# Ordering of the Vector engine's score pipeline in the edge phases that run in "neg" mode

A Trainium2 kernel in raw Bass, reviewed for correctness before it was run.

## The reference

~~~python
import numpy as np
import jax
import jax.numpy as jnp
def _softmax(x, axis=-1):
    return jax.nn.softmax(x, axis=axis)
def _gelu(x):
    return jax.nn.gelu(x, approximate=True)
def _silu(x):
    return jax.nn.silu(x)
def _sigmoid(x):
    return jax.nn.sigmoid(x)
def _layernorm(x, axis=-1, eps=1e-05):
    m = jnp.mean(x, axis=axis, keepdims=True)
    v = jnp.var(x, axis=axis, keepdims=True)
    return (x - m) / jnp.sqrt(v + eps)
def _scatter_add(tgt, idx, src, axis=0):
    return tgt.at[idx].add(src)
def _segment_sum(src, seg, n):
    return jax.ops.segment_sum(src, seg, n)
kernel_name = 'mk_gnn_resnorm_d4_gnn_r8_ddeac1'
def setup_inputs(seed: int=0):
    np.random.seed(seed)
    _w = jnp.asarray
    def _rec_inputs():
        import jax
        import jax.numpy as jnp
        _gk = jax.random.key(seed)
        x = -0.0003713 + 1 * jax.random.normal(jax.random.fold_in(_gk, 1), (6250, 256), jnp.float32)
        src = jax.random.randint(jax.random.fold_in(_gk, 2), (100000,), 0, 6250, jnp.int32)
        dst = jax.random.randint(jax.random.fold_in(_gk, 3), (100000,), 0, 6250, jnp.int32)
        _o = jnp.argsort(dst, stable=True)
        src = src[_o]
        dst = dst[_o]
        return (x, src, dst)
    x, src, dst = _rec_inputs()
    def _L0_gnn_setup():
        import jax, jax.numpy as jnp
        import numpy as np
        N, E, FIN, H, FO = (6250, 100000, 256, 8, 32)
        key = jax.random.key(seed)
        ks = jax.random.split(key, 7)
        node_features = jax.random.normal(ks[0], (N, FIN), dtype=jnp.float32)
        edge_index = jax.random.randint(ks[1], (2, E), 0, N, dtype=jnp.int32).astype(jnp.int64)
        Wp = jax.random.normal(ks[2], (H * FO, FIN), dtype=jnp.float32) * (1.0 / np.sqrt(FIN))
        a_src = jax.random.normal(ks[3], (1, H, FO), dtype=jnp.float32) * 0.1
        a_trg = jax.random.normal(ks[4], (1, H, FO), dtype=jnp.float32) * 0.1
        Wskip = jax.random.normal(ks[5], (H * FO, FIN), dtype=jnp.float32) * (1.0 / np.sqrt(FIN))
        bias = jnp.zeros((H * FO,), dtype=jnp.float32)
        return {'node_features': node_features, 'edge_index': edge_index, 'Wp': Wp, 'a_src': a_src, 'a_trg': a_trg, 'Wskip': Wskip, 'bias': bias}
    _L0_gnn_all = _L0_gnn_setup()
    _L0_gnn_in = {k: v for k, v in _L0_gnn_all.items() if k in ('Wp', 'a_src', 'a_trg', 'Wskip', 'bias')}
    del _L0_gnn_all
    def _L1_gnn_setup():
        import jax, jax.numpy as jnp
        import numpy as np
        N_NODES = 6250
        LN_EPS = 1e-05
        def _sage_conv(x, src, dst, W_l, b_l, W_r):
            msg_sum = jax.ops.segment_sum(x[src], dst, num_segments=N_NODES)
            cnt = jax.ops.segment_sum(jnp.ones((src.shape[0],), x.dtype), dst, num_segments=N_NODES)
            mean = msg_sum / jnp.maximum(cnt, 1.0)[:, None]
            return mean @ W_l + b_l + x @ W_r
        def _layer_norm(x, g, b):
            mu = jnp.mean(x, axis=-1, keepdims=True)
            var = jnp.mean(jnp.square(x - mu), axis=-1, keepdims=True)
            return (x - mu) * jax.lax.rsqrt(var + LN_EPS) * g + b
        key = jax.random.key(seed)
        ks = jax.random.split(key, 6)
        d_in, d_hid, d_out = (256, 256, 256)
        E = 100000
        s = lambda d: 1.0 / np.sqrt(d)
        return {'x': jax.random.normal(ks[0], (N_NODES, d_in), jnp.float32), 'edge_index': jax.random.randint(ks[1], (2, E), 0, N_NODES, jnp.int64), 'W_l1': jax.random.normal(ks[2], (d_in, d_hid), jnp.float32) * s(d_in), 'b_l1': jnp.zeros((d_hid,), jnp.float32), 'W_r1': jax.random.normal(ks[3], (d_in, d_hid), jnp.float32) * s(d_in), 'ln1_g': jnp.ones((d_hid,), jnp.float32), 'ln1_b': jnp.zeros((d_hid,), jnp.float32), 'W_l2': jax.random.normal(ks[4], (d_hid, d_out), jnp.float32) * s(d_hid), 'b_l2': jnp.zeros((d_out,), jnp.float32), 'W_r2': jax.random.normal(ks[5], (d_hid, d_out), jnp.float32) * s(d_hid), 'ln2_g': jnp.ones((d_out,), jnp.float32), 'ln2_b': jnp.zeros((d_out,), jnp.float32)}
    _L1_gnn_all = _L1_gnn_setup()
    _L1_gnn_in = {k: v for k, v in _L1_gnn_all.items() if k in ('W_l1', 'b_l1', 'W_r1', 'ln1_g', 'ln1_b', 'W_l2', 'b_l2', 'W_r2', 'ln2_g', 'ln2_b')}
    del _L1_gnn_all
    def _L2_gnn_setup():
        import jax, jax.numpy as jnp
        import numpy as np
        ALPHA = 0.2
        LN_EPS = 1e-05
        def _gat_layer(x, src, dst, W, b, a, g, beta, N, concat):
            h = x @ W.T + b
            d = W.shape[0]
            s_src = h @ a[:d]
            s_dst = h @ a[d:]
            score = s_src[src] + s_dst[dst]
            e = jnp.exp(-jax.nn.leaky_relu(score, ALPHA))
            h_prime = jax.ops.segment_sum(e[:, None] * h[dst], src, num_segments=N)
            mu = jnp.mean(h_prime, axis=-1, keepdims=True)
            var = jnp.var(h_prime, axis=-1, keepdims=True)
            h_prime = (h_prime - mu) * jax.lax.rsqrt(var + LN_EPS) * g + beta
            return jax.nn.elu(h_prime) if concat else h_prime
        key = jax.random.key(seed)
        ks = jax.random.split(key, 13)
        N, E, F, D, H = (6250, 100000, 256, 64, 8)
        S = 0.02
        inp = {'embeds': jax.random.normal(ks[0], (N, F), dtype=jnp.float32), 'W_heads': jax.random.normal(ks[1], (H, D, F), dtype=jnp.float32) * S, 'b_heads': jax.random.normal(ks[2], (H, D), dtype=jnp.float32) * S, 'a_heads': jax.random.normal(ks[3], (H, 2 * D), dtype=jnp.float32) * S, 'g_heads': jnp.ones((H, D), dtype=jnp.float32), 'beta_heads': jnp.zeros((H, D), dtype=jnp.float32), 'W_out': jax.random.normal(ks[4], (F, D * H), dtype=jnp.float32) * S, 'b_out': jax.random.normal(ks[5], (F,), dtype=jnp.float32) * S, 'a_out': jax.random.normal(ks[6], (2 * F,), dtype=jnp.float32) * S, 'g_out': jnp.ones((F,), dtype=jnp.float32), 'beta_out': jnp.zeros((F,), dtype=jnp.float32), 'edge_index': jax.random.randint(ks[7], (2, E), 0, N, dtype=jnp.int32)}
        return inp
    _L2_gnn_all = _L2_gnn_setup()
    _L2_gnn_in = {k: v for k, v in _L2_gnn_all.items() if k in ('W_heads', 'b_heads', 'a_heads', 'g_heads', 'beta_heads', 'W_out', 'b_out', 'a_out', 'g_out', 'beta_out')}
    del _L2_gnn_all
    def _L3_gnn_setup():
        import jax, jax.numpy as jnp
        import numpy as np
        N = 6250
        E = 100000
        H = 256
        HEADS = 4
        OUT = H // HEADS
        NEG_SLOPE = 0.2
        EPS = 1e-05
        key = jax.random.key(seed)
        ks = jax.random.split(key, 6)
        s = 1.0 / np.sqrt(H)
        x = jax.random.normal(ks[0], (N, H), dtype=jnp.float32)
        edge_index = jax.random.randint(ks[1], (2, E), 0, N, dtype=jnp.int32)
        W = jax.random.normal(ks[2], (H, HEADS * OUT), dtype=jnp.float32) * s
        att_src = jax.random.normal(ks[3], (HEADS, OUT), dtype=jnp.float32) * s
        att_dst = jax.random.normal(ks[4], (HEADS, OUT), dtype=jnp.float32) * s
        bias = jnp.zeros((H,), dtype=jnp.float32)
        gamma = jnp.ones((H,), dtype=jnp.float32)
        beta = jnp.zeros((H,), dtype=jnp.float32)
        return {'x': x, 'edge_index': edge_index, 'W': W, 'att_src': att_src, 'att_dst': att_dst, 'bias': bias, 'gamma': gamma, 'beta': beta}
    _L3_gnn_all = _L3_gnn_setup()
    _L3_gnn_in = {k: v for k, v in _L3_gnn_all.items() if k in ('W', 'att_src', 'att_dst', 'bias', 'gamma', 'beta')}
    del _L3_gnn_all
    return {'x': x, 'src': src, 'dst': dst, 'L0_gnn_Wp': _L0_gnn_in['Wp'], 'L0_gnn_a_src': _L0_gnn_in['a_src'], 'L0_gnn_a_trg': _L0_gnn_in['a_trg'], 'L0_gnn_Wskip': _L0_gnn_in['Wskip'], 'L0_gnn_bias': _L0_gnn_in['bias'], 'L1_gnn_W_l1': _L1_gnn_in['W_l1'], 'L1_gnn_b_l1': _L1_gnn_in['b_l1'], 'L1_gnn_W_r1': _L1_gnn_in['W_r1'], 'L1_gnn_ln1_g': _L1_gnn_in['ln1_g'], 'L1_gnn_ln1_b': _L1_gnn_in['ln1_b'], 'L1_gnn_W_l2': _L1_gnn_in['W_l2'], 'L1_gnn_b_l2': _L1_gnn_in['b_l2'], 'L1_gnn_W_r2': _L1_gnn_in['W_r2'], 'L1_gnn_ln2_g': _L1_gnn_in['ln2_g'], 'L1_gnn_ln2_b': _L1_gnn_in['ln2_b'], 'L2_gnn_W_heads': _L2_gnn_in['W_heads'], 'L2_gnn_b_heads': _L2_gnn_in['b_heads'], 'L2_gnn_a_heads': _L2_gnn_in['a_heads'], 'L2_gnn_g_heads': _L2_gnn_in['g_heads'], 'L2_gnn_beta_heads': _L2_gnn_in['beta_heads'], 'L2_gnn_W_out': _L2_gnn_in['W_out'], 'L2_gnn_b_out': _L2_gnn_in['b_out'], 'L2_gnn_a_out': _L2_gnn_in['a_out'], 'L2_gnn_g_out': _L2_gnn_in['g_out'], 'L2_gnn_beta_out': _L2_gnn_in['beta_out'], 'L3_gnn_W': _L3_gnn_in['W'], 'L3_gnn_att_src': _L3_gnn_in['att_src'], 'L3_gnn_att_dst': _L3_gnn_in['att_dst'], 'L3_gnn_bias': _L3_gnn_in['bias'], 'L3_gnn_gamma': _L3_gnn_in['gamma'], 'L3_gnn_beta': _L3_gnn_in['beta']}
def reference(x, src, dst, L0_gnn_Wp, L0_gnn_a_src, L0_gnn_a_trg, L0_gnn_Wskip, L0_gnn_bias, L1_gnn_W_l1, L1_gnn_b_l1, L1_gnn_W_r1, L1_gnn_ln1_g, L1_gnn_ln1_b, L1_gnn_W_l2, L1_gnn_b_l2, L1_gnn_W_r2, L1_gnn_ln2_g, L1_gnn_ln2_b, L2_gnn_W_heads, L2_gnn_b_heads, L2_gnn_a_heads, L2_gnn_g_heads, L2_gnn_beta_heads, L2_gnn_W_out, L2_gnn_b_out, L2_gnn_a_out, L2_gnn_g_out, L2_gnn_beta_out, L3_gnn_W, L3_gnn_att_src, L3_gnn_att_dst, L3_gnn_bias, L3_gnn_gamma, L3_gnn_beta):
    import jax
    import jax.numpy as jnp
    def _L0_gnn_ref(node_features, edge_index, Wp, a_src, a_trg, Wskip, bias):
        import jax, jax.numpy as jnp
        import numpy as np
        N, E, FIN, H, FO = (6250, 100000, 256, 8, 32)
        x = node_features
        src, trg = (edge_index[0], edge_index[1])
        proj = (x @ Wp.T).reshape(-1, H, FO)
        scores_src = jnp.sum(proj * a_src, axis=-1)
        scores_trg = jnp.sum(proj * a_trg, axis=-1)
        s = scores_src[src] + scores_trg[trg]
        s = jax.nn.leaky_relu(s, negative_slope=0.2)
        s = s - jnp.max(s)
        exp_s = jnp.exp(s)
        denom = jax.ops.segment_sum(exp_s, trg, num_segments=N)
        attn = exp_s / (denom[trg] + 1e-16)
        weighted = proj[src] * attn[:, :, None]
        out = jax.ops.segment_sum(weighted, trg, num_segments=N)
        out = out + (x @ Wskip.T).reshape(-1, H, FO)
        out = out.reshape(-1, H * FO) + bias
        return jax.nn.elu(out)
    def _L1_gnn_ref(x, edge_index, W_l1, b_l1, W_r1, ln1_g, ln1_b, W_l2, b_l2, W_r2, ln2_g, ln2_b):
        import jax, jax.numpy as jnp
        import numpy as np
        N_NODES = 6250
        LN_EPS = 1e-05
        def _sage_conv(x, src, dst, W_l, b_l, W_r):
            msg_sum = jax.ops.segment_sum(x[src], dst, num_segments=N_NODES)
            cnt = jax.ops.segment_sum(jnp.ones((src.shape[0],), x.dtype), dst, num_segments=N_NODES)
            mean = msg_sum / jnp.maximum(cnt, 1.0)[:, None]
            return mean @ W_l + b_l + x @ W_r
        def _layer_norm(x, g, b):
            mu = jnp.mean(x, axis=-1, keepdims=True)
            var = jnp.mean(jnp.square(x - mu), axis=-1, keepdims=True)
            return (x - mu) * jax.lax.rsqrt(var + LN_EPS) * g + b
        src, dst = (edge_index[0], edge_index[1])
        h = _sage_conv(x, src, dst, W_l1, b_l1, W_r1)
        h = jax.nn.relu(_layer_norm(h, ln1_g, ln1_b))
        h = _sage_conv(h, src, dst, W_l2, b_l2, W_r2)
        h = jax.nn.relu(_layer_norm(h, ln2_g, ln2_b))
        return h
    def _L2_gnn_ref(embeds, W_heads, b_heads, a_heads, g_heads, beta_heads, W_out, b_out, a_out, g_out, beta_out, edge_index):
        import jax, jax.numpy as jnp
        import numpy as np
        ALPHA = 0.2
        LN_EPS = 1e-05
        def _gat_layer(x, src, dst, W, b, a, g, beta, N, concat):
            h = x @ W.T + b
            d = W.shape[0]
            s_src = h @ a[:d]
            s_dst = h @ a[d:]
            score = s_src[src] + s_dst[dst]
            e = jnp.exp(-jax.nn.leaky_relu(score, ALPHA))
            h_prime = jax.ops.segment_sum(e[:, None] * h[dst], src, num_segments=N)
            mu = jnp.mean(h_prime, axis=-1, keepdims=True)
            var = jnp.var(h_prime, axis=-1, keepdims=True)
            h_prime = (h_prime - mu) * jax.lax.rsqrt(var + LN_EPS) * g + beta
            return jax.nn.elu(h_prime) if concat else h_prime
        N = embeds.shape[0]
        src, dst = (edge_index[0], edge_index[1])
        H = W_heads.shape[0]
        heads = [_gat_layer(embeds, src, dst, W_heads[i], b_heads[i], a_heads[i], g_heads[i], beta_heads[i], N, concat=True) for i in range(H)]
        x = jnp.concatenate(heads, axis=1)
        out = _gat_layer(x, src, dst, W_out, b_out, a_out, g_out, beta_out, N, concat=False)
        return jax.nn.elu(out)
    def _L3_gnn_ref(x, edge_index, W, att_src, att_dst, bias, gamma, beta):
        import jax, jax.numpy as jnp
        import numpy as np
        N = 6250
        E = 100000
        H = 256
        HEADS = 4
        OUT = H // HEADS
        NEG_SLOPE = 0.2
        EPS = 1e-05
        n = x.shape[0]
        loop = jnp.arange(n, dtype=edge_index.dtype)
        src = jnp.concatenate([edge_index[0], loop])
        dst = jnp.concatenate([edge_index[1], loop])
        h = (x @ W).reshape(n, HEADS, OUT)
        a_s = jnp.einsum('nhd,hd->nh', h, att_src)
        a_d = jnp.einsum('nhd,hd->nh', h, att_dst)
        alpha = jax.nn.leaky_relu(a_s[src] + a_d[dst], NEG_SLOPE)
        amax = jax.ops.segment_max(alpha, dst, num_segments=n)
        ex = jnp.exp(alpha - amax[dst])
        denom = jax.ops.segment_sum(ex, dst, num_segments=n)
        coef = ex / denom[dst]
        msg = coef[:, :, None] * h[src]
        agg = jax.ops.segment_sum(msg, dst, num_segments=n)
        out = agg.reshape(n, H) + bias
        out = jax.nn.relu(out)
        y = out + x
        mu = jnp.mean(y, axis=-1, keepdims=True)
        var = jnp.var(y, axis=-1, keepdims=True)
        return (y - mu) * jax.lax.rsqrt(var + EPS) * gamma + beta
    edge_index = jnp.stack([src, dst])
    x = _layernorm(x + _L0_gnn_ref(x, edge_index, L0_gnn_Wp, L0_gnn_a_src, L0_gnn_a_trg, L0_gnn_Wskip, L0_gnn_bias), axis=-1)
    x = _layernorm(x + _L1_gnn_ref(x, edge_index, L1_gnn_W_l1, L1_gnn_b_l1, L1_gnn_W_r1, L1_gnn_ln1_g, L1_gnn_ln1_b, L1_gnn_W_l2, L1_gnn_b_l2, L1_gnn_W_r2, L1_gnn_ln2_g, L1_gnn_ln2_b), axis=-1)
    x = _layernorm(x + _L2_gnn_ref(x, L2_gnn_W_heads, L2_gnn_b_heads, L2_gnn_a_heads, L2_gnn_g_heads, L2_gnn_beta_heads, L2_gnn_W_out, L2_gnn_b_out, L2_gnn_a_out, L2_gnn_g_out, L2_gnn_beta_out, edge_index), axis=-1)
    x = _layernorm(x + _L3_gnn_ref(x, edge_index, L3_gnn_W, L3_gnn_att_src, L3_gnn_att_dst, L3_gnn_bias, L3_gnn_gamma, L3_gnn_beta), axis=-1)
    return x
_drawn_inputs = setup_inputs
def setup_inputs(seed=0):
    import zlib
    import numpy as np
    out = dict(_drawn_inputs(seed))
    spreads = {'L0_gnn_bias': (0.0, 0.1),
     'L1_gnn_b_l1': (0.0, 0.1),
     'L1_gnn_ln1_g': (1.0, 0.2),
     'L1_gnn_ln1_b': (0.0, 0.1),
     'L1_gnn_b_l2': (0.0, 0.1),
     'L1_gnn_ln2_g': (1.0, 0.2),
     'L1_gnn_ln2_b': (0.0, 0.1),
     'L2_gnn_g_heads': (1.0, 0.2),
     'L2_gnn_beta_heads': (0.0, 0.1),
     'L2_gnn_g_out': (1.0, 0.2),
     'L2_gnn_beta_out': (0.0, 0.1),
     'L3_gnn_bias': (0.0, 0.1),
     'L3_gnn_gamma': (1.0, 0.2),
     'L3_gnn_beta': (0.0, 0.1)}
    factors = {'L0_gnn_a_trg': 2.888,
     'L2_gnn_a_heads': 7.461,
     'L2_gnn_a_out': 8.0,
     'L3_gnn_att_src': 3.609,
     'L3_gnn_att_dst': 8.0}
    for name, (base, spread) in spreads.items():
        noise = np.random.default_rng([zlib.crc32(name.encode()), seed]).standard_normal(out[name].shape)
        drawn = base * np.exp(spread * noise) if base else spread * noise
        out[name] = jnp.asarray(drawn.astype(out[name].dtype))
    for name, factor in factors.items():
        out[name] = (out[name] * factor).astype(out[name].dtype)
    return out
~~~

## The kernel before

This version failed with a data race:

~~~text
RaceCondition: Single-core race (core 0)
WRITE(raw_3) without proper synchronization with prior op READ(raw_3) which is DVE instruction #6240, but this WRITE is only synchronized with DVE instructions through #6239.
Prior Instruction I-14127 : DVE TensorTensor out=[dt.float32@rows_3_set+520:[[10400, 128], [1, 512]]] in=[dt.float32@rows_3_set+520:[[10400, 128], [1, 512]], dt.float32@raw_3_set+8:[[64, 128], [1, 8], [0, 64]]] op=AluOpType.mult 
Current Instruction I-14137 : DVE TensorTensor wait:S[gathered2]>=8512 out=[dt.float32@raw_3_set:[[64, 128], [1, 32]]] in=[dt.float32@ps_own0_3_set:[[512, 128], [1, 32]], dt.float32@rows_3_set+4672:[[10400, 128], [520, 4], [1, 8]]] op=AluOpType.add  update:S[vec_step]++1
~~~

Parts that the change does not touch are left out, as marked.

~~~python
from contextlib import ExitStack
import concourse.bass as bass
from concourse import mybir
F32 = mybir.dt.float32
BF16 = mybir.dt.bfloat16
I32 = mybir.dt.int32
ALU = mybir.AluOpType
ACT = mybir.ActivationFunctionType
AX_X = mybir.AxisListType.X
RMAX = bass.bass_isa.ReduceOp.max
P = 128
N_NODES = 6250
N_EDGES = 100000
D = 256
NB = -(-N_NODES // P)
NP = NB * P
EP = 125
EC = N_EDGES // EP
G = 2
C = 4
R = 5
U = 2 * R
GC = C // G
GB = GC * U
GROUPS = -(-((N_EDGES + NB * (G * P - 1)) // (G * P)) // GB) * GB
CHUNKS = GROUPS // GC
BODIES = CHUNKS // U
TILES = GROUPS * G
TG = 2 * GC + GROUPS + GB
SC = 8
STAGES = EC // SC
KB = 7
BATCHES = NB // KB
BIG = 1.0e30
LN_EPS = 1e-5
SLOPE = 0.2
EMPTY = 200
class Shared:
    pass
class Tally:
# ... lines 41 to 45 left out
    def turn(self, i):
        if isinstance(i, int) and i == 0:
            self.settle()
            self.start, self.per_turn = self.value, 0
# ... lines 50 to 56 left out
    def settle(self, turns=None):
        if turns is not None:
            self.value = self.start + (turns - 1) * self.per_turn
        self.value, self.n = self.value + self.n, 0
def wait(eng, sem, value):
    if isinstance(value, int) and value <= 0:
        return
    eng.wait_ge(sem, value)
# ... lines 65 to 69 left out
def is_first(i):
    return isinstance(i, int) and i == 0
def wide(ap, shape):
    return ap.to_broadcast(shape)
def place_edges(nc, m, way, key, other):
    sc = ExitStack()
    with sc:
        def sb(name, shape, dt=F32):
            return sc.enter_context(nc.sbuf_tensor(f"{name}_{way}", shape, dt))
        def ps(name):
            return sc.enter_context(nc.psum_tensor(f"{name}_{way}", [P, 512], F32))
# ... lines 81 to 162 left out
                settled(dve.tensor_scalar(tile_i[:], key_i[:], 7, None, ALU.logical_shift_right))
                settled(dve.tensor_copy(blk[:], tile_i[:]))
                head = chain.value + chain.n
                with dve.Fori(0, NB) as b:
                    dve.tensor_scalar(member[:, bass.ds(b * EC, EC)], blk[:], m.iota_row[0:EP, bass.ds(b, 1)], 0.0,
                                      ALU.is_equal, ALU.add, accum_out=total[:, bass.ds(b, 1)]).then_inc(m.vec_step, 1)
                chain = Tally(head + NB)
                dve.wait_ge(m.vec_step, head + NB)
                dve.memset(m.mark[:], 0.0).then_inc(m.counted, 1)
                dve.wait_ge(m.summed_up, 3 * way + 1)
                settled(dve.tensor_scalar(groups_f[:], ps_total[:, 0:NB], float(G * P - 1), None, ALU.add))
                settled(dve.tensor_copy(groups_i[:], groups_f[:]))
                settled(dve.tensor_scalar(groups_i[:], groups_i[:], 8, None, ALU.logical_shift_right))
                settled(dve.tensor_copy(groups_f[:], groups_i[:]))
                dve.tensor_tensor_scan(group_end[:], groups_f[:], zeros_b[:], 0.0, ALU.add, ALU.add).then_inc(m.ended, 1)
                dve.wait_ge(m.ended, 2 * way + 1)
                settled(dve.tensor_tensor(groups_f[:], group_end[:], groups_f[:], ALU.subtract))
                settled(dve.scalar_tensor_tensor(first[:], groups_f[0:EP, :], float(G * P), ps_before[0:EP, 0:NB], ALU.mult, ALU.add))
                settled(dve.tensor_scalar(first[:], first[:], -1.0, None, ALU.add))
                dve.wait_ge(m.summed_up, 3 * way + 2)
                settled(dve.tensor_copy(end_col[0:NB, :], ps_end[0:NB, 0:1]))
                dve.wait_ge(m.numbered, way + 1)
                settled(dve.tensor_copy(passed[:], group_i[:]))
                dve.tensor_scalar(passed[:], passed[:], end_col[0:NB, 0:1], None, ALU.is_ge).then_inc(m.ended, 1)
                dve.wait_ge(m.summed_up, 3 * way + 3)
                settled(dve.tensor_scalar(block_f[:], ps_group[0:1, 0:GROUPS], float(NB - 1), None, ALU.min))
                settled(dve.tensor_copy(m.group_block[way][0:1, 2 * GC:2 * GC + GROUPS], block_f[:]))
                head = chain.value + chain.n
                with dve.Fori(0, NB) as b:
                    dve.tensor_tensor_scan(count[:], member[:, bass.ds(b * EC, EC)], zero[:], first[:, bass.ds(b, 1)], ALU.add, ALU.add).then_inc(m.vec_step, 1)
                    dve.wait_ge(m.vec_step, head + 3 * b + 1)
                    dve.tensor_tensor(chosen[:], count[:], member[:, bass.ds(b * EC, EC)], ALU.mult).then_inc(m.vec_step, 1)
                    dve.wait_ge(m.vec_step, head + 3 * b + 2)
                    dve.tensor_tensor(rank[:], rank[:], chosen[:], ALU.add).then_inc(m.vec_step, 1)
                    dve.wait_ge(m.vec_step, head + 3 * b + 3)
                chain = Tally(head + 3 * NB)
                settled(dve.tensor_copy(key_i[:], rank[:]))
                settled(dve.tensor_scalar(tile_i[:], key_i[:], 7, None, ALU.logical_shift_right))
                settled(dve.tensor_scalar(key_i[:], key_i[:], P - 1, None, ALU.bitwise_and))
                settled(dve.tensor_scalar(count[:], key_i[:], float(TILES), None, ALU.mult))
                dve.tensor_tensor(slotted[:, :, 0], count[:], tile_i[:], ALU.add).then_inc(m.slotted, 1)
                dve.wait_ge(m.slotted, way + 1)
                m.at["vec"] = chain.value + chain.n
def edge_phase(nc, m, way, table, width, feat, heads, own, mode):
    sc = ExitStack()
    summed_cols = feat if mode in ("sum", "neg") else width
    acc = m.acc[:, 0:NB * summed_cols].rearrange("p (b w) -> p b w", w=summed_cols)
    m.acc_view = acc
    weights = mode != "sum"
    T = m.T[table]
    at = dict(m.at)
    hw = feat // heads if heads else 0
    slot_rows = m.meta[way].rearrange("(p t) k -> p t k", p=P)
    with sc:
        def sb(name, shape, dt=F32):
            return sc.enter_context(nc.sbuf_tensor(f"{name}_{table}", shape, dt))
        slots = sb("slots", [P, R, C, 2], I32)
        rows = sb("rows", [P, R, C, width])
        node = sb("node", [P, 2, C])
        onehot = sb("onehot", [P, R, C, P])
        turned = sb("turned", [P, 2, C, P])
        raw = sb("raw", [P, 2, C, 8])
        score = sb("score", [P, 2, C, 8])
        pad = sb("pad", [P, 2, C])
        ps_turned = [sc.enter_context(nc.psum_tensor(f"ps_turned{k}_{table}", [P, C, P], F32)) for k in range(2)]
        ps_own = [sc.enter_context(nc.psum_tensor(f"ps_own{k}_{table}", [P, 512], F32)) for k in range(2)]
        ps_sum = [sc.enter_context(nc.psum_tensor(f"ps_sum{k}_{table}", [P, 512], F32)) for k in range(2 * GC)]
        c0, w0, g0 = at["chunk"], at["wchunk"], at["chunk"] * GC
        iota_b = m.iota_row[:].rearrange("p (c n) -> p c n", c=1).to_broadcast([P, C, P])
        def rounds(i, u):
            return 2 * i + u // R
        with nc.Block() as block:
            @block.sync
            def _(sp):
                def body(i):
                    for u in range(U):
                        n = U * i + u
                        if not (isinstance(n, int) and n < R):
                            sp.wait_ge(m.summed, g0 + GC * (n - R + 1))
                        sp.dma_start(slots[:, u % R, :, :], slot_rows[:, bass.ds(n * C, C), :]).then_inc(m.slots_in[u % R], 16)
                turns(sp, BODIES, body)
            @block.gpsimd
            def _(pool):
                def body(i):
                    for u in range(U):
                        n = U * i + u
                        if not (isinstance(n, int) and n < R):
                            pool.wait_ge(m.summed, g0 + GC * (n - R + 1))
                        pool.wait_ge(m.slots_in[u % R], at["slots"] + 16 * (rounds(i, u) + 1))
                        pool.sem_inc(m.pool_passed, 1)
                        for j in range(C):
                            pool.indirect_dma_start(
                                rows[:, u % R, j, :], None, T,
                                bass.IndirectOffsetOnAxis(ap=slots[:, u % R, j, 0:1], axis=0)).then_inc(m.gathered[u % R], 16)
                turns(pool, BODIES, body)
                for r in range(R):
                    pool.wait_ge(m.gathered[r], at["gathered"] + 16 * C * 2 * BODIES)
            @block.scalar
            def _(act):
                if not weights:
                    return
                def copy_onehot(n, k):
                    act.wait_ge(m.onehot_turned, w0 + n + 1)
                    act.copy(turned[:, k, :, :], ps_turned[k][:]).then_inc(m.onehot_copied, 1)
                def exponentials(n, u):
                    act.wait_ge(m.scored, w0 + n + 1)
                    out = raw[:, u % 2, :, 0:heads] if mode == "neg" else rows[:, u % R, :, feat:feat + heads]
                    act.activation(out, score[:, u % 2, :, 0:heads], ACT.Exp,
                                   bias=m.neg_bound[:, 0:1] if mode == "gat" else 0.0,
                                   scale=-1.0 if mode == "neg" else 1.0).then_inc(m.exped, 1)
                copy_onehot(0, 0)
                copy_onehot(1, 1)
                exponentials(0, 0)
                def body(i):
                    for u in range(U):
                        n = U * i + u
                        if not (isinstance(n, int) and n + 2 >= CHUNKS):
                            copy_onehot(n + 2, u % 2)
                        if not (isinstance(n, int) and n + 1 >= CHUNKS):
                            exponentials(n + 1, u + 1)
                turns(act, BODIES, body)
            @block.tensor
            def _(pe):
                regs = [pe.alloc_register(f"pe_block{q}_{table}") for q in range(GB)]
                def load_blocks(start):
                    pe.reg_load(regs, m.group_block[way][0:1, bass.ds(start, GB)])
                    return [pe.snap(r, min_val=0, max_val=NB - 1) for r in regs]
                def turn_onehot(n, u):
                    pe.wait_ge(m.onehot_built, c0 + n + 1)
                    if not (isinstance(n, int) and n < 2):
                        pe.wait_ge(m.onehot_copied, w0 + n - 1)
                    for j in range(C):
                        last = pe.transpose(ps_turned[u % 2][:, j, :], onehot[:, u % R, j, :], m.ident[:])
                    last.then_inc(m.onehot_turned, 1)
                def own_scores(n, u, blocks):
                    pe.wait_ge(m.onehot_copied, w0 + n + 1)
                    if not (isinstance(n, int) and n < 2):
                        pe.wait_ge(m.scored, w0 + n - 1)
                    for j in range(C):
                        last = pe.matmul(ps_own[u % 2][:, j * 8:j * 8 + own], turned[:, u % 2, j, :],
                                         m.sall[:, bass.ds(blocks[j // G], 1), 8:8 + own],
                                         start=True, stop=True)
                    last.then_inc(m.own_scored, 1)
                def sums(n, i, u):
                    if weights:
                        pe.wait_ge(m.weighted, w0 + n + 1)
                    else:
                        pe.wait_ge(m.onehot_built, c0 + n + 1)
                        pe.wait_ge(m.gathered[u % R], at["gathered"] + 16 * C * (rounds(i, u) + 1))
                    for q in range(GC):
                        if not (isinstance(n, int) and n < 2):
                            pe.wait_ge(m.added, g0 + GC * (n - 2) + q + 1)
                        for j in range(G):
                            last = pe.matmul(ps_sum[GC * (u % 2) + q][:, 0:summed_cols], onehot[:, u % R, G * q + j, :],
                                             rows[:, u % R, G * q + j, 0:summed_cols],
                                             start=(j == 0), stop=(j == G - 1))
                        last.then_inc(m.summed, 1)
                if weights:
                    turn_onehot(0, 0)
                    turn_onehot(1, 1)
                    own_scores(0, 0, load_blocks(2 * GC))
                def body(i):
                    if weights:
                        blocks = load_blocks(GB * i + 3 * GC)
                    for u in range(U):
                        n = U * i + u
                        if weights and not (isinstance(n, int) and n + 1 >= CHUNKS):
                            own_scores(n + 1, u + 1, blocks[GC * u:GC * u + GC])
                        if weights and not (isinstance(n, int) and n + 2 >= CHUNKS):
                            turn_onehot(n + 2, u + 2)
                        if u > 0:
                            sums(n - 1, i, u - 1)
                        elif not is_first(i):
                            sums(n - 1, i - 1, U - 1)
                turns(pe, BODIES, body)
                sums(CHUNKS - 1, BODIES - 1, U - 1)
            @block.vector
            def _(dve):
                regs = [dve.alloc_register(f"dve_block{q}_{table}") for q in range(GB)]
                steps = Tally(at["vec"])
                def step(ins):
                    ins.then_inc(m.vec_step, 1)
                    return steps.next()
                def number_nodes(n, i, u):
                    dve.wait_ge(m.slots_in[u % R], at["slots"] + 16 * (rounds(i, u) + 1))
                    return step(dve.tensor_copy(node[:, u % 2, :], slots[:, u % R, :, 1]))
                def build_onehot(n, u, numbered):
                    if not (isinstance(n, int) and n < R):
                        dve.wait_ge(m.summed, g0 + GC * (n - R + 1))
                    dve.wait_ge(m.vec_step, numbered)
                    if weights:
                        dve.tensor_scalar(pad[:, u % 2, :], node[:, u % 2, :], float(P), BIG if mode == "neg" else -BIG,
                                          ALU.is_ge, ALU.mult).then_inc(m.padded, 1)
                    dve.tensor_tensor(onehot[:, u % R, :, :], iota_b, wide(node[:, u % 2, :].rearrange("p (c n) -> p c n", n=1), [P, C, P]),
                                      ALU.is_equal).then_inc(m.onehot_built, 1)
                def score_steps(n, i, u):
                    mine = ps_own[u % 2][:, 0:C * 8].rearrange("p (c h) -> p c h", h=8)
                    r, s = raw[:, u % 2, :, 0:heads], score[:, u % 2, :, 0:heads]
                    dve.wait_ge(m.own_scored, w0 + n + 1)
                    dve.wait_ge(m.gathered[u % R], at["gathered"] + 16 * C * (rounds(i, u) + 1))
                    yield step(dve.tensor_tensor(r, mine[:, :, 0:heads], rows[:, u % R, :, feat:feat + heads], ALU.add))
                    yield step(dve.scalar_tensor_tensor(s, r, SLOPE, r, ALU.mult, ALU.max))
                    if mode == "shift":
                        yield step(dve.tensor_tensor(s, s, mine[:, :, heads:2 * heads], ALU.subtract))
                    dve.wait_ge(m.padded, w0 + n + 1)
                    last = dve.tensor_tensor(s, s, wide(pad[:, u % 2, :].rearrange("p (c n) -> p c n", n=1), [P, C, heads]), ALU.add)
                    if mode == "gat":
                        yield step(last)
                        best = m.score_max[:].rearrange("p (c h) -> p c h", h=8)
                        last = dve.tensor_tensor(best, best, s, ALU.max)
                    last.then_inc(m.scored, 1)
                def weigh(u, j):
                    r = rows[:, u % R, j, 0:feat]
                    w = raw[:, u % 2, j, 0:heads] if mode == "neg" else rows[:, u % R, j, feat:feat + heads]
                    if heads == 1:
                        return dve.tensor_scalar(r, r, w, None, ALU.mult)
                    r = r.rearrange("p (h w) -> p h w", w=hw)
                    return dve.tensor_tensor(r, r, wide(w.rearrange("p (h w) -> p h w", w=1), [P, heads, hw]), ALU.mult)
                def add_sums(n, u, blocks):
                    for q in range(GC):
                        dve.wait_ge(m.summed, g0 + GC * n + q + 1)
                        wait(dve, m.added, g0 + GC * n + q)
                        place = acc[:, bass.ds(blocks[q], 1), :]
                        dve.tensor_tensor(place, place, ps_sum[GC * (u % 2) + q][:, 0:summed_cols].rearrange("p (b w) -> p b w", b=1),
                                          ALU.add).then_inc(m.added, 1)
                def load_blocks(start):
                    dve.reg_load(regs, m.group_block[way][0:1, bass.ds(start, GB)])
                    return [dve.snap(r, min_val=0, max_val=NB - 1) for r in regs]
                dve.wait_ge(m.vec_step, step(dve.memset(m.acc[:, 0:NB * summed_cols], 0.0)))
                for n in range(2):
                    build_onehot(n, n, number_nodes(n, 0, n))
                if weights:
                    for done in score_steps(0, 0, 0):
                        dve.wait_ge(m.vec_step, done)
                def body(i):
                    steps.turn(i)
                    blocks = load_blocks(GB * i)
                    for u in range(U):
                        n = U * i + u
                        last_one = isinstance(n, int) and n + 1 >= CHUNKS
                        last_two = isinstance(n, int) and n + 2 >= CHUNKS
                        if not last_two:
                            numbered = number_nodes(n + 2, i, u + 2)
                        if weights:
                            scores = iter(()) if last_one else score_steps(n + 1, i, u + 1)
                            done = next(scores, None)
                            dve.wait_ge(m.exped, w0 + n + 1)
                            for j in range(C):
                                last = weigh(u, j)
                                if j == C - 1:
                                    last.then_inc(m.weighted, 1)
                                if j == 0 and not last_two:
                                    build_onehot(n + 2, u + 2, numbered)
                                if done is not None:
                                    dve.wait_ge(m.vec_step, done)
                                    done = next(scores, None)
                            while done is not None:
                                dve.wait_ge(m.vec_step, done)
                                done = next(scores, None)
                        elif not last_two:
                            build_onehot(n + 2, u + 2, numbered)
                        if not (isinstance(n, int) and n < 2):
                            add_sums(n - 2, u, blocks[GC * u:GC * u + GC])
                turns(dve, BODIES, body)
                steps.settle()
                blocks = load_blocks(GROUPS)
                add_sums(CHUNKS - 2, 0, blocks[0:GC])
                add_sums(CHUNKS - 1, 1, blocks[GC:2 * GC])
                dve.wait_ge(m.added, g0 + GROUPS)
                m.at["vec"] = steps.value
    m.at["chunk"] += CHUNKS
    if weights:
        m.at["wchunk"] += CHUNKS
    m.at["gathered"] += 16 * C * 2 * BODIES
    m.at["slots"] += 16 * 2 * BODIES
def make_products(pe, m, ph, p, tiles, w, cols):
    def turned(kb):
        wait(pe, m.x_copied, p + kb - (kb > 0))
        parts = tiles(kb)
        for c, part in enumerate(parts):
            last = pe.transpose(ph.ps_x[kb % 2][:, c * P:(c + 1) * P], part, m.ident[:])
        last.then_inc(m.x_turned, 1)
        return len(parts)
    n = turned(0)
    for kb in range(KB):
        if kb + 1 < KB:
            turned(kb + 1)
        pe.wait_ge(m.x_copied, p + kb + 1)
        wait(pe, m.product_taken, p + kb - (kb > 0))
        for c in range(n):
            for a in range(0, cols, 512):
                b = min(a + 512, cols)
                last = pe.matmul(ph.ps_y[kb % 2][:, a:b], ph.xT[:, kb % 2, c * P:(c + 1) * P], w[:, c, a:b],
                                 start=(c == 0), stop=(c == n - 1))
        last.then_inc(m.product, 1)
def copy_turned(act, m, ph, p, n):
    for kb in range(KB):
        act.wait_ge(m.x_turned, p + kb + 1)
        wait(act, m.product, p + kb - (kb > 0))
        act.copy(ph.xT[:, kb % 2, 0:n * P], ph.ps_x[kb % 2][:, 0:n * P]).then_inc(m.x_copied, 1)
def take_products(dve, m, ph, p, take):
    for kb in range(KB):
        dve.wait_ge(m.product, p + kb + 1)
        take(kb, ph.ps_y[kb % 2]).then_inc(m.product_taken, 1)
def normalize(dve, m, ph, v, y):
    for kb in range(KB):
        last = dve.bn_stats(ph.stats[:, kb, :], y[:, kb, :])
    v.settled(last)
    st, s = ph.stats, ph.small
    dve.tensor_tensor(s[:, :, 0], st[:, :, 1], st[:, :, 4], ALU.add)
    dve.tensor_tensor(s[:, :, 1], st[:, :, 1], st[:, :, 4], ALU.subtract)
    v.settled(dve.tensor_tensor(s[:, :, 2], st[:, :, 2], st[:, :, 5], ALU.add))
    dve.tensor_scalar(s[:, :, 3], s[:, :, 0], -0.5, None, ALU.mult)
    v.settled(dve.scalar_tensor_tensor(s[:, :, 4], s[:, :, 1], 0.25, s[:, :, 1], ALU.mult, ALU.mult))
    v.settled(dve.scalar_tensor_tensor(s[:, :, 5], s[:, :, 2], 1.0 / D, s[:, :, 4], ALU.mult, ALU.add))
    v.hand_over(dve.tensor_scalar(s[:, :, 6], s[:, :, 5], LN_EPS, None, ALU.add))
    v.take_over()
    v.settled(dve.reciprocal(s[:, :, 0], s[:, :, 7]))
    for kb in range(KB):
        last = dve.tensor_scalar(y[:, kb, :], y[:, kb, :], s[:, kb, 3:4], s[:, kb, 0:1], ALU.add, ALU.mult)
    v.settled(last)
def root(act, m, ph, a):
    a.take_over()
    a.hand_over(act.activation(ph.small[:, :, 7], ph.small[:, :, 6], ACT.Sqrt))
def elu_parts(act, m, a, z, e):
    a.take_over()
    a.settled(act.activation(e, z, ACT.Relu, scale=-1.0))
    a.settled(act.activation(e, e, ACT.Exp, scale=-1.0))
    a.hand_over(act.activation(z, z, ACT.Relu))
class Hand:
    def __init__(self, eng, own, out, into, at_own, at_out, at_in):
        self.eng, self.own, self.out, self.into = eng, own, out, into
        self.steps, self.outs, self.ins = Tally(at_own), Tally(at_out), Tally(at_in)
    def settled(self, ins):
        ins.then_inc(self.own, 1)
        self.eng.wait_ge(self.own, self.steps.next())
    def hand_over(self, ins):
        ins.then_inc(self.out, 1)
        self.outs.next()
    def take_over(self):
        self.eng.wait_ge(self.into, self.ins.next())
    def turn(self, i):
        for t in (self.steps, self.outs, self.ins):
            t.turn(i)
    def settle(self):
        for t in (self.steps, self.outs, self.ins):
            t.settle()
def vector_side(dve, m):
    return Hand(dve, m.vec_step, m.for_act, m.for_vec, m.at["vec"], m.at["for_act"], m.at["for_vec"])
def scalar_side(act, m):
    return Hand(act, m.act_step, m.for_vec, m.for_act, m.at["act"], m.at["for_vec"], m.at["for_act"])
def rows_of(table, i):
    return table.rearrange("(b p) w -> p b w", p=P)[:, bass.ds(i * KB, KB), :]
def fold(pe, m, ps, rows, heads, n_rows, n_cols, count):
    for k in range(n_cols):
        for c in range(n_rows):
            last = pe.matmul(ps[:, k * 16:k * 16 + count], rows[:, c, k * P:(k + 1) * P], heads[:, c, 0:count],
                             start=(c == 0), stop=(c == n_rows - 1))
    return last
class NodePhase:
    def __init__(self, nc, m, name):
        self.nc, self.m, self.name = nc, m, name
        self.scope = ExitStack()
    def sb(self, name, shape, dt=F32):
        return self.scope.enter_context(self.nc.sbuf_tensor(f"{name}_{self.name}", shape, dt))
    def buffers(self, parts):
        self.stats = self.sb("stats", [P, KB, 6])
        self.small = self.sb("small", [P, KB, 8])
        self.xT = self.sb("xT", [P, 2, parts * P])
        self.ps_x = [self.scope.enter_context(self.nc.psum_tensor(f"ps_x{k}_{self.name}", [P, 512], F32)) for k in range(2)]
        self.ps_y = [self.scope.enter_context(self.nc.psum_tensor(f"ps_y{k}_{self.name}", [P, 1024], F32)) for k in range(2)]
        self.ps_f = self.scope.enter_context(self.nc.psum_tensor(f"ps_f_{self.name}", [P, 512], F32))
    def traffic(self, sp, weights, loads, stores):
        m = self.m
        for tile, src in weights:
            sp.dma_start(tile, src).then_inc(m.weights_in, 16)
        def body(i):
            for tile, table in loads:
                sp.dma_start(tile, rows_of(table, i)).then_inc(m.rows_in, 16)
            sp.wait_ge(m.rows_made, m.at["rows_made"] + i + 1)
            for tile, table in stores:
                sp.dma_start(rows_of(table, i), tile).then_inc(m.rows_out, 16)
            if stores:
                sp.wait_ge(m.rows_out, m.at["rows_out"] + 16 * len(stores) * (i + 1))
                sp.sem_inc(m.sync_passed, 1)
        turns(sp, BATCHES, body)
    def close(self, weights, loads, stores, products, for_pe, sides):
        at = self.m.at
        at["weights_in"] += 16 * len(weights)
        at["rows_in"] += 16 * len(loads) * BATCHES
        at["rows_out"] += 16 * len(stores) * BATCHES
        at["rows_made"] += BATCHES
        at["product"] += products * KB * BATCHES
        at["for_pe"] += for_pe * BATCHES
        v, a = sides
        at["vec"] = v.steps.value
        assert v.outs.value == (a.ins.value if a else v.outs.value)
        assert v.ins.value == (a.outs.value if a else v.ins.value)
        at["for_act"], at["for_vec"] = v.outs.value, v.ins.value
        if a:
            at["act"] = a.steps.value
# ... lines 564 to 713 left out
def phase_sage(nc, m, A, layer):
# ... lines 715 to 727 left out
    if last_one:
        F = 2 * D
# ... lines 730 to 824 left out
def phase_4(nc, m, A):
    ph = NodePhase(nc, m, "n4")
    ph.buffers(4)
    F, H = 2 * D, 8
    HW = F // H
# ... lines 830 to 848 left out
    with nc.Block() as block:
# ... lines 850 to 880 left out
        def _(dve):
# ... lines 882 to 890 left out
            def body(i):
                v.turn(i)
                if not is_first(i):
                    dve.wait_ge(m.rows_out, at["rows_out"] + 16 * i)
                sums = acc[:, bass.ds(i * KB, KB), :].rearrange("p b (h w) -> p (b h) w", h=H)
# ... lines 896 to 1070 left out
def build(nc, A, out):
    ctx = ExitStack()
    with ctx:
        def sb(name, shape, dt=F32):
            return ctx.enter_context(nc.sbuf_tensor(name, shape, dt))
        def sem(name):
            return ctx.enter_context(nc.semaphore(name))
        def dram(name, shape, dt=F32):
            return nc.dram_tensor(name, shape, dt, kind="Internal").ap()
# ... lines 1080 to 1133 left out
        m.exped = sem("exped")
        m.weighted = sem("weighted")
        m.summed = sem("summed")
        m.added = sem("added")
# ... lines 1138 to 1140 left out
        with ExitStack() as sc:
            row_i = sc.enter_context(nc.sbuf_tensor("row_i", [P, P], I32))
            col_i = sc.enter_context(nc.sbuf_tensor("col_i", [P, 1], I32))
# ... lines 1144 to 1160 left out
        phase_0(nc, m, A)
        edge_phase(nc, m, way=0, table=0, width=D + 9, feat=D, heads=8, own=8, mode="gat")
        phase_1(nc, m, A)
        edge_phase(nc, m, way=0, table=1, width=D, feat=D, heads=0, own=0, mode="sum")
        phase_sage(nc, m, A, 1)
        edge_phase(nc, m, way=0, table=2, width=D, feat=D, heads=0, own=0, mode="sum")
        phase_sage(nc, m, A, 2)
        edge_phase(nc, m, way=1, table=3, width=2 * D + 8, feat=2 * D, heads=8, own=8, mode="neg")
        phase_4(nc, m, A)
        edge_phase(nc, m, way=1, table=4, width=D + 1, feat=D, heads=1, own=1, mode="neg")
        phase_5(nc, m, A)
        edge_phase(nc, m, way=0, table=5, width=D + 4, feat=D, heads=4, own=8, mode="shift")
        phase_6(nc, m, A, out)
def kernel(**inputs):
# ... lines 1175 to 1208 left out
    A = {k: nc.dram_tensor(f"in_{k}", v.shape, mybir.dt.from_np(v.dtype), kind="ExternalInput").ap() for k, v in laid.items()}
    out = nc.dram_tensor("out", (NP, D), F32, kind="ExternalOutput").ap()
# ... lines 1211 to 1214 left out
~~~

## The change

In "neg" mode the exponentials are written back into `raw`, and `weigh` reads them from there as per-head weights, so a `raw` half stays live until its chunk has been weighed. Chunk n's first score step writes the half that chunk n-2 used. The change makes that step wait until `m.weighted` shows chunk n-2 fully weighed. The first two chunks have no predecessor and skip the wait, and the other modes keep their weights in `rows` and are left as they were.

~~~diff
--- before.py
+++ after.py
@@ -359,8 +359,10 @@
                     mine = ps_own[u % 2][:, 0:C * 8].rearrange("p (c h) -> p c h", h=8)
                     r, s = raw[:, u % 2, :, 0:heads], score[:, u % 2, :, 0:heads]
                     dve.wait_ge(m.own_scored, w0 + n + 1)
                     dve.wait_ge(m.gathered[u % R], at["gathered"] + 16 * C * (rounds(i, u) + 1))
+                    if mode == "neg" and not (isinstance(n, int) and n < 2):
+                        dve.wait_ge(m.weighted, w0 + n - 1)
                     yield step(dve.tensor_tensor(r, mine[:, :, 0:heads], rows[:, u % R, :, feat:feat + heads], ALU.add))
                     yield step(dve.scalar_tensor_tensor(s, r, SLOPE, r, ALU.mult, ALU.max))
                     if mode == "shift":
                         yield step(dve.tensor_tensor(s, s, mine[:, :, heads:2 * heads], ALU.subtract))
~~~

## The check

The check is the build for the chip, then a run in the instruction-level simulator with its race detector on. The run must end, and the outputs must be finite and agree with the reference within bounds. The ways it can end:

A. it passes
B. a data race: two accesses to the same memory (SBUF, PSUM or DRAM) that nothing orders, a PSUM bank conflict among them
C. a semaphore race: a wait that different increments can meet, or an increment or clear that is not ordered with a wait and can change what the wait sees
D. deadlock or hang: instructions wait on each other for ever, whether the build finds the cycle, the simulator stops, or the run times out
E. NaN or inf turns up in an output or on the way
F. wrong values: finite, but they differ from the reference by more than the check allows
G. a read of memory that was never written or still holds another tile's data, or an access out of bounds
H. the build refuses the kernel: no space, an operand or instruction that the hardware rules do not allow, or a check of the builder such as low-precision accumulation
I. the chip stops the program with an error

## The review, before the run

**The reported race.** `raw` has two halves, indexed by `u % 2`. In body n the Vector engine issues `weigh(u, j)` for j = 0..3. It interleaves `score_steps(n + 1, ...)`, whose first step writes `raw[:, (u + 1) % 2]`, the half chunk n-1 used. "neg" mode yields only two steps. The last `vec_step` wait therefore comes at j = 1 and covers the `scalar_tensor_tensor` issued before `weigh(u, 1)`. The weighs at j = 1, 2, 3 stay uncovered, as the message says (read #6240, synchronised through #6239).

The Trainium skill ("VectorE: DVE Perf Modes") warns, for a read after a write, that back-to-back Vector instructions are not a data fence; the message shows that this write after a read is not ordered by the queue either, so a wait or an explicit drain is needed.

**Value of the new wait.** `weigh` at j = 3 of chunk k raises `m.weighted` to `w0 + k + 1`. Chunk n needs chunk n-2, which is `w0 + n - 1`, exactly the value written. With `score_steps(2)` in body 1, it waits for `w0 + 1`, chunk 0's increment. `w0` is 220 for table 3 and 440 for table 4, because only weighted phases advance `wchunk` and only they increment `weighted`. The guard skips n = 0 and 1, the first uses of each half. The loop form of n is not an int, so it always waits.

**Other trips.** From body 2 on, `add_sums` at q = 1 waits for the `added` of q = 0, issued after all four weighs, so steady state was already ordered. Only the start, bodies 0 and 1, was open. `score_steps(2)` and `score_steps(3)` are both covered now.

**Deadlock.** The awaited increment belongs to an instruction earlier in the same queue whose own waits have passed. No cycle arises, and `Tally` counts are unchanged.

**Rest of "neg" mode, start included:**
- `raw` against ScalarE: chunk n-2's Exp write is covered by `m.exped` in body n-2. Chunk n's Exp waits for `scored`, which follows the new wait.
- `score`: its reader is Exp of chunk n-2, covered by the same `exped` wait.
- `node`: `number_nodes(n + 2)` rewrites what `build_onehot(n)` read in body n-2. The step wait at j = 1 there comes after it.
- `pad`: the reader is the last score step in body n-1. `exped >= w0 + n + 1` implies `scored`.
- `onehot`, `rows`, `slots`: reuse at distance R = 5 waits for `summed` of chunk n-5, which follows `weighted` and the transposes.
- `ps_own`: PE waits for `scored` of chunk n-2.
- `turned`, `ps_turned`: ordered through `onehot_turned`, `onehot_copied` and PE order.
- `ps_sum`: guarded by `added`. Banks are 2 + 2 + 4 = 8, and the 512 fp32 sum columns fill one bank, the limit in the Trainium skill ("PSUM — Partial Sum Buffer").

**Table 4** (one head) uses `tensor_scalar` with `raw[:, u % 2, j, 0:1]`. The buffers and the new wait are the same.

**Table 5** ("shift") reads `raw` only in the second step, which is waited for. Its weights lie in `rows`, as in "gat", and the extra subtract is a settled step that reads `ps_own` before `scored`.

**Indices.** BODIES = 22, CHUNKS = 220, GROUPS = 440. This agrees with the message: three phases of 64·2·22 = 2816 give 8448, and 8448 + 64 = 8512. `add_sums` reads group_block from GC·n, which is group GC·(n-2) after the 2·GC lead. PE starts at 2·GC + GC·(n+1). Both are right.

**Numerics.** Padding adds 1e30 before `exp(-s)`, giving 0, and node 200 matches no one-hot column. The new wait itself computes nothing.

**Build.** The before version was built and ran into table 3. The change adds ten waits per loop body, with expressions of a form already used, such as `w0 + n - 1` on PE.

**Least trust.** The run has never been seen past chunk 2 of table 3. The bodies of `phase_4`, `phase_5` and `phase_6` are mostly not shown. Their shared helpers hold up: in `make_products`, `p + kb - (kb > 0)` is the right count for two-deep buffers with KB = 7, and `copy_turned` mirrors it. A leftover ordering or value fault there is the main remaining risk.

Chances: A 0.70, B 0.11, C 0.03, D 0.03, E 0.02, F 0.07, G 0.02, H 0.01, I 0.01.

Forecast: A

## The result

The version passed the check.

## Why

**The race that was reported.** The message can be placed by counting. The write waits for `S[gathered2]>=8512`. Three earlier phases add 64·2·22 = 2816 each, so the base is 8448, and one more round of 64 gives slot 2, round 0: chunk 2. The prior read takes `raw_3_set+8` and `rows_3_set+520`. These are half 0 with j = 1 and slot 0 with j = 1, which is `weigh` at j = 1 of chunk 0.

In chunk 0's trip the instruction before that weigh is the `scalar_tensor_tensor` of chunk 1. The `dve.wait_ge(m.vec_step, done)` after the weigh waits only for that step. This agrees with "only synchronized with DVE instructions through #6239" while the read is #6240. "neg" yields two steps, so no later step wait that is passed before chunk 2's write covers j = 1, 2 and 3.

**What closes it.** `last.then_inc(m.weighted, 1)` sits on j = C - 1, the last weigh. Chunk k raises `weighted` to `w0 + k + 1`, so `dve.wait_ge(m.weighted, w0 + n - 1)` asks for chunk n-2, the last user of that half. Chunk 2 waits for `w0 + 1`. The two versions differ only in this wait. One run raced and the other passed, which decides that it removes the reported race.

**Where it is needed.** By the code, the trips of chunks 0 and 1 run no `add_sums`. Chunk 3's first step, in chunk 2's trip, was therefore open too. From chunk 2's trip on, `wait(dve, m.added, g0 + GC * n + q)` at q = 1 waits for an addition issued after that trip's weighs, so later chunks were ordered already.

**Small slips that would break it (none run):**
- `w0 + n - 2` asks chunk 2 for `w0`, which is already met, and the race stays.
- `w0 + n` puts the waiter first: chunk n's first score step comes before the weighs in chunk n-1's trip, and the weigh that would raise `weighted` comes later in the same Vector queue. The queue would wait on itself.
- `c0` in place of `w0` gives 660 + 1 for chunk 2 of table 3. `weighted` can reach only 440 in that phase, so the wait never ends.

**ScalarE on the same buffer.** Exp of chunk n-2 writes `raw`, and `dve.wait_ge(m.exped, w0 + n + 1)` in that chunk's trip is passed before chunk n's first step. Exp of chunk n waits for `scored`, raised after the new wait.

**Not settled.** No run shows whether table 4 would have raced without the wait, whether chunk 3 alone would have been reported, or what the extra waits cost in time.

## On a chip

The Trainium skill ("ScalarE: Activation LUTs") reports a measured error of up to 165 ULP for exp and a loose table budget for sqrt, and the kernel uses both. Whether the bounds still hold on a chip, and what the added waits cost there, is not run.

## The review in hindsight

The forecast was right. The deciding step was to find which weighs the last `vec_step` wait left uncovered in "neg" mode, then match `w0 + n - 1` to the increment on j = 3 of chunk n-2. The check that the awaited increment stands earlier in the same queue closed the deadlock.

The observation that `add_sums` already ordered the steady state also agrees with the code, though no run tests it. It limited the hole to chunks 2 and 3, which fits a report at chunk 2.

One real flaw is in the wording. "bodies 0 and 1", "body 1" and "body 2" there mean the trip of one chunk, while the code's `body(i)` holds ten chunks, and "ten waits per loop body" uses that other sense. With a whole number for i = 0, the first body would hold nine waits, because the guard drops chunk 1.

## What to carry to other kernels

When a buffer with two halves is written and read by one engine, do not count on queue order. Find the last reader of the half and check that a wait passed before the next write covers that reader, not merely an instruction before it. A mode with fewer pipelined steps loses the waits that came with those steps, and the first trips lack the waits that later stages bring, so trace each mode through its start. For a wait on the engine's own semaphore, work out which instruction makes the increment and confirm that it stands earlier in the queue.
